# AdaLN transformer block with 16-head attention and three-layer feed-forward network

A Trainium2 kernel in raw Bass, and a series of changes to it. Each change is traced through the code, then its result is given.

The kernel streams eight batches through five engines; the stages work at batch offsets from -2 to 2, so every engine's program covers b from -2 to 9, with `Fori` over the middle batches. Q and K are split into three BF16 parts in `SQ` and `SK`, and SP copies them into the stacked rows of `QH` and `KH`, where three more rows carry the negated row maxima less one against rows of ones. PE forms `logits` in `SA` for the maxima, `scores` in `Z`, the product with V in `OP`, and all other products in `MB`. ScalarE, VectorE and Pool turn `Z` into a cubic in `cub`, and ScalarE takes the reciprocal of 2 minus it by Ln and Exp into the ring `prob`. Semaphores with counts that grow per batch order every reuse of a buffer; the transfers into `QH`, `KH`, `num` and `den` have one semaphore per group or per half.

## The inputs

The reference program's inputs, by name, type and shape:

~~~text
L0_attn_x: float32 [8, 512, 128]
L0_attn_w_qkv: float32 [384, 128]
L0_attn_w_out: float32 [128, 128]
L0_attn_b_out: float32 [128]
L0_ffn_k0: bool [256, 512]
L0_ffn_k1: bool [512, 512]
L0_ffn_k2: bool [512, 128]
L0_ffn_s0: float32 []
L0_ffn_s1: float32 []
L0_ffn_s2: float32 []
L0_c: float32 [8, 128]
L0_wmod: float32 [128, 768]
~~~

## The kernel

This version passes the check below.

~~~python
from contextlib import ExitStack
import concourse.bass as bass
from concourse import mybir
F32 = mybir.dt.float32
BF16 = mybir.dt.bfloat16
U8 = mybir.dt.uint8
ALU = mybir.AluOpType
ACT = mybir.ActivationFunctionType
AX_X = mybir.AxisListType.X
P = 128
B = 8
S = 512
D = 128
H = 16
HD = D // H
QUAD = 4
NQ = H // QUAD
TB = S // P
HALF = 2 * S
F = 512
KC = F // P
PARTS = 3
NROW = PARTS * PARTS * HD
EPS = 1e-5
LOADS = 11
SCALE = HD ** -0.5
PATHS = [("VAVD"[n % 4], "D") for n in range(H)]
P_RING = 8
F_RING = 2
LAG = 2
def before(kinds, n, h):
    return sum(PATHS[m][k] in kinds for m in range(H) for k in range(2) if (m, k) <= (n, h))
N_D = before("D", H, 0)
N_A = before("A", H, 0)
N_V = before("V", H, 0)
N_P = N_A + N_V
assert N_D % 2 == 0 and N_P % 2 == 0
MISC = [
    (0, 0, "hT", 1), (0, 1, "mT0", 0), (1, 0, "q", 1), (2, 0, "k", 1), (3, 0, "h2T", -2), (3, 1, "l0_0", -2),
    (4, 0, "l0_1", -2), (4, 1, "mT1", 0), (5, 0, "l0_2", -2), (5, 1, "l0_3", -2), (6, 1, "l1_0", -2),
    (7, 1, "l1_1", -2), (8, 1, "mT2", 0), (9, 0, "l1_2", -2), (10, 0, "proj", -1), (10, 1, "l1_3", -2),
    (11, 1, "x1", -1), (12, 1, "mT3", 1), (13, 0, "l2", -2), (14, 0, "v", 1), (14, 1, "y", -2),
]
def live(beta):
    return not isinstance(beta, int) or 0 <= beta < B
def adaln_block(nc, x, w_qkv, w_out, b_out, k0, k1, k2, s0, s1, s2, c, wmod, out):
    x_t = x.rearrange("b (t p) d -> p (b t) d", p=P)
    out_t = out.rearrange("b (t p) d -> p (b t) d", p=P)
    with ExitStack() as ctx:
        def sb(name, shape, dt=F32):
            return ctx.enter_context(nc.sbuf_tensor(name, shape, dt))
        def sem(name):
            return ctx.enter_context(nc.semaphore(name))
        Z = ctx.enter_context(nc.psum_tensor("Z", [P, 2, HALF], F32))
        SA = ctx.enter_context(nc.psum_tensor("SA", [P, 2, S], F32))
        OP = ctx.enter_context(nc.psum_tensor("OP", [P, S], F32))
        MB = ctx.enter_context(nc.psum_tensor("MB", [P, S], F32))
        MB4 = MB[:, :].rearrange("p (t d) -> p t d", t=TB)
        QH = sb("QH", [NROW + PARTS, H, S], BF16)
        KH = sb("KH", [NROW + PARTS, H, S], BF16)
        prob = sb("prob", [P, P_RING, TB * S])
        cub = sb("cub", [P, F_RING, 2, HALF])
        sq = sb("sq", [P, 2, HALF])
        zc = sb("zc", [P, 2, HALF])
        Vq = sb("Vq", [P, TB, H, 2 * HD])
        Vn = sb("Vn", [P, TB, H, HD])
        SQ = sb("SQ", [P, PARTS, S], BF16)
        SK = sb("SK", [P, PARTS, S], BF16)
        rem = sb("rem", [P, 2, S])
        mx = sb("mx", [P, 2, QUAD * TB])
        ms = sb("ms", [QUAD * TB, P])
        mrem = sb("mrem", [QUAD * TB, P])
        mp = sb("mp", [QUAD * TB, PARTS, P], BF16)
        OT = sb("OT", [P, 2, S])
        num = sb("num", [P, S])
        den = sb("den", [P, S])
        xa = sb("xa", [P, TB, D])
        xn = sb("xn", [P, TB, D])
        hT = sb("hT", [P, S])
        xb = sb("xb", [P, TB, D])
        z12 = sb("z12", [P, S])
        x1 = sb("x1", [P, TB, D])
        x1k = sb("x1k", [P, TB, D])
        x1n = sb("x1n", [P, TB, D])
        h2T = sb("h2T", [P, S])
        hid = [sb("hid0", [P, KC, S]), sb("hid1", [P, KC, S])]
        y = sb("y", [P, TB, D])
        wq = sb("wq", [P, D])
        wk = sb("wk", [P, D])
        wv = sb("wv", [P, D])
        wo = sb("wo", [P, D])
        W0 = sb("W0", [P, F])
        W1 = sb("W1", [P, KC, F])
        W2 = sb("W2", [P, KC, D])
        ident = sb("ident", [P, P])
        mod = sb("mod", [P, 8, B])
        gtmp = sb("gtmp", [P, 3, B])
        sv = sb("sv", [P, 3])
        bo = sb("bo", [P, 1])
        st1 = sb("st1", [P, TB, 6])
        mv1 = sb("mv1", [P, TB, 2])
        rs1 = sb("rs1", [P, TB])
        st2 = sb("st2", [P, TB, 6])
        mv2 = sb("mv2", [P, TB, 2])
        rs2 = sb("rs2", [P, TB])
        epst = sb("epst", [P, 1])
        stage = prob[:, 0, :]
        w_rows = stage[:, 0:4 * D].rearrange("p (k d) -> p k d", k=4)
        wm = stage[:, 512:512 + 6 * D]
        cT = stage[:, 1280:1280 + B]
        csil = stage[:, 1296:1296 + B]
        c_rows = stage[0:B, 1408:1408 + D]
        c_exp = stage[0:B, 1536:1536 + D]
        c_inv = stage[0:B, 1664:1664 + D]
        c_sil = stage[0:B, 1792:1792 + D]
        k_u8 = prob[:, 1, :].bitcast(U8)
        k0u = k_u8[:, 0:2 * F].rearrange("p (a n) -> p a n", a=2)
        k1u = k_u8[:, 1024:1024 + KC * F].rearrange("p (a n) -> p a n", a=KC)
        k2u = k_u8[:, 4096:4096 + KC * D].rearrange("p (a n) -> p a n", a=KC)
        s_ld = sem("s_ld")
        s_id = sem("s_id")
        s_apart = sem("s_apart")
        s_su_pe = sem("s_su_pe")
        s_su_v = sem("s_su_v")
        s_su_a = sem("s_su_a")
        s_su_g = sem("s_su_g")
        s_z = sem("s_z")
        s_sq = sem("s_sq")
        s_za = sem("s_za")
        s_zv = sem("s_zv")
        s_cv = sem("s_cv")
        s_q1 = sem("s_q1")
        s_cp = sem("s_cp")
        s_ln = sem("s_ln")
        s_p = sem("s_p")
        s_pv = sem("s_pv")
        s_a = sem("s_a")
        s_mx = sem("s_mx")
        s_ms = sem("s_ms")
        s_mp = sem("s_mp")
        s_mrow = [sem(f"s_mrow{g}") for g in range(NQ)]
        s_qk = [sem(f"s_qk{g}") for g in range(NQ)]
        s_ot = sem("s_ot")
        s_gat = [sem(f"s_gat{g}") for g in range(2)]
        s_vq = sem("s_vq")
        s_one = sem("s_one")
        s_made = {m[2]: sem("made_" + m[2]) for m in MISC}
        s_taken = {m[2]: sem("taken_" + m[2]) for m in MISC}
        s_part1 = sem("s_part1")
        s_part2 = sem("s_part2")
        s_part3 = sem("s_part3")
        s_xa = sem("s_xa")
        s_xb = sem("s_xb")
        s_st1 = sem("s_st1")
        s_mv1 = sem("s_mv1")
        s_ln1 = sem("s_ln1")
        s_rs1 = sem("s_rs1")
        s_xn = sem("s_xn")
        s_st2 = sem("s_st2")
        s_mv2 = sem("s_mv2")
        s_ln2 = sem("s_ln2")
        s_rs2 = sem("s_rs2")
        s_x1n = sem("s_x1n")
        s_x1k = sem("s_x1k")
        s_dln = sem("s_dln")
        s_dinv = sem("s_dinv")
        s_att = sem("s_att")
        s_out = sem("s_out")
        def need(eng, s, n):
            if not isinstance(n, int) or n > 0:
                eng.wait_ge(s, n)
        def apart(eng, b):
            if not isinstance(b, int):
                eng.sem_inc(s_apart)
        def z_taken(eng, b, n, h):
            kind = PATHS[n][h]
            s, per = {"D": (s_cv, N_D), "A": (s_za, N_A), "V": (s_zv, N_V)}[kind]
            need(eng, s, b * per + before(kind, n, h))
        def cubic_ready(eng, b, n, h):
            if PATHS[n][h] == "D":
                need(eng, s_cv, b * N_D + before("D", n, h))
            else:
                need(eng, s_cp, b * N_P + before("AV", n, h))
        def batches(body):
            def run(eng):
                for b in range(-2, 2):
                    body(b)
                with eng.Fori(2, B - 2) as b:
                    body(b)
                for b in range(B - 2, B + 2):
                    body(b)
            return run
        def col(i, b):
            return mod[:, i, bass.ds(b, 1)]
        block = ctx.enter_context(nc.Block())
        def pe_setup(pe):
            pe.wait_ge(s_id, 2)
            pe.wait_ge(s_ld, LOADS * 16)
            for i in range(4):
                mm = nc.tensor.transpose(MB4[:, i, :], w_rows[:, i, :], ident[:, :])
            mm.then_inc(s_su_pe, 1)
            pe.wait_ge(s_su_v, 9)
            nc.tensor.transpose(MB[:, 0:B], c_sil, ident[0:B, 0:B]).then_inc(s_su_pe, 1)
            pe.wait_ge(s_su_v, 10)
            for i in range(6):
                mm = nc.tensor.matmul(MB[:, 64 + i * B:64 + (i + 1) * B], wm[:, i * D:(i + 1) * D], csil,
                                      start=True, stop=True)
            mm.then_inc(s_su_pe, 1)
            pe.wait_ge(s_su_v, 19)
            pe.wait_ge(s_one, 2)
        def misc_prev(b, i):
            while True:
                i, b = (i - 1, b) if i else (len(MISC) - 1, b - 1)
                if live(b + MISC[i][3]):
                    return MISC[i][2], b + MISC[i][3]
                if isinstance(b, int) and b < -2:
                    return None
        def misc_product(pe, b, i):
            _, _, name, off = MISC[i]
            beta = b + off
            if not live(beta):
                return
            prev = misc_prev(b, i)
            if prev:
                need(pe, s_taken[prev[0]], prev[1] + 1)
            if name == "hT":
                pe.wait_ge(s_xn, beta + 1)
                for t in range(TB):
                    mm = nc.tensor.transpose(MB4[:, t, :], xn[:, t, :], ident[:, :])
            elif name[:2] == "mT":
                g = int(name[2])
                need(pe, s_mx, 64 * beta + 16 * ((g + 1) % NQ if name != "mT3" else 0) + 16)
                gg = (g + 1) % NQ
                mm = nc.tensor.transpose(MB[0:QUAD * TB, 0:P], mx[:, gg % 2, :], ident[:, :])
            elif name in "qk":
                pe.wait_ge(s_taken["hT"], beta + 1)
                mm = nc.tensor.matmul(MB[:, :], (wq if name == "q" else wk)[:, :], hT[:, :], start=True, stop=True)
            elif name == "v":
                for t in range(TB):
                    mm = nc.tensor.matmul(MB4[:, t, :], hT[:, t * P:(t + 1) * P], wv[:, :], start=True, stop=True)
            elif name == "proj":
                pe.wait_ge(s_att, beta + 1)
                mm = nc.tensor.matmul(MB[:, :], wo[:, :], num[:, :], start=True, stop=True)
            elif name == "x1":
                pe.wait_ge(s_taken["proj"], beta + 1)
                for t in range(TB):
                    mm = nc.tensor.transpose(MB4[:, t, :], z12[:, t * P:(t + 1) * P], ident[:, :])
            elif name == "h2T":
                pe.wait_ge(s_x1n, beta + 1)
                for t in range(TB):
                    mm = nc.tensor.transpose(MB4[:, t, :], x1n[:, t, :], ident[:, :])
            elif name[:2] == "l0":
                pe.wait_ge(s_taken["h2T"], beta + 1)
                m = int(name[3])
                mm = nc.tensor.matmul(MB[:, :], W0[:, m * P:(m + 1) * P], h2T[:, :], start=True, stop=True)
            elif name[:2] == "l1":
                for m in range(KC):
                    pe.wait_ge(s_taken[f"l0_{m}"], beta + 1)
                m = int(name[3])
                for kc in range(KC):
                    mm = nc.tensor.matmul(MB[:, :], W1[:, kc, m * P:(m + 1) * P], hid[0][:, kc, :],
                                          start=(kc == 0), stop=(kc == KC - 1))
            elif name == "l2":
                for m in range(KC):
                    pe.wait_ge(s_taken[f"l1_{m}"], beta + 1)
                for kc in range(KC):
                    mm = nc.tensor.matmul(MB[:, :], W2[:, kc, :], hid[1][:, kc, :],
                                          start=(kc == 0), stop=(kc == KC - 1))
            elif name == "y":
                pe.wait_ge(s_taken["l2"], beta + 1)
                for t in range(TB):
                    mm = nc.tensor.transpose(MB4[:, t, :], z12[:, t * P:(t + 1) * P], ident[:, :])
            mm.then_inc(s_made[name], 1)
        def pe_batch(pe, b):
            def scores(n, h):
                if not live(b):
                    return
                if n % QUAD == 0 and h == 0:
                    need(pe, s_mrow[n // QUAD], (b + 1) * PARTS * 16)
                if n:
                    z_taken(pe, b, n - 1, h)
                elif not isinstance(b, int) or b:
                    z_taken(pe, b - 1, H - 1, h)
                for t in range(2):
                    k0_ = (2 * h + t) * P
                    mm = nc.tensor.matmul(Z[:, h, t * S:(t + 1) * S], KH[:, n, k0_:k0_ + P], QH[:, n, :],
                                          start=True, stop=True)
                mm.then_inc(s_z, 1)
            def logits(n, qts):
                beta, g = (b, n // QUAD + 2) if n < 8 else (b + 1, n // QUAD - 2)
                if not live(beta):
                    return
                hh = QUAD * g + n % QUAD
                if n % QUAD == 0 and qts[0] == 0:
                    need(pe, s_qk[g], (beta + 1) * 2 * PARTS * PARTS * 16)
                for qt in qts:
                    i = 64 * beta + TB * hh + qt
                    need(pe, s_mx, i - 1)
                    nc.tensor.matmul(SA[:, qt % 2, :], QH[0:NROW, hh, qt * P:(qt + 1) * P], KH[0:NROW, hh, :],
                                     start=True, stop=True).then_inc(s_a, 1)
            def with_v(n):
                q = (n - LAG) // QUAD - 1
                tb = (n - LAG) % QUAD
                beta, g = (b, q) if q >= 0 else (b - 1, q + NQ)
                if not live(beta):
                    return
                if tb == 0:
                    need(pe, s_p, H * beta + QUAD * g + QUAD)
                    need(pe, s_vq, NQ * beta + g + 1)
                    need(pe, s_ot, NQ * beta + g)
                for j in range(QUAD):
                    hh = QUAD * g + j
                    mm = nc.tensor.matmul(OP[32 * j:32 * j + 2 * HD, :], Vq[:, tb, hh, :],
                                          prob[:, hh % P_RING, tb * S:(tb + 1) * S],
                                          start=(tb == 0), stop=(tb == TB - 1), skip_group_check=True)
                mm.then_inc(s_pv, 1)
            for n in range(H):
                scores(n, 0)
                logits(n, (0, 1))
                with_v(n)
                misc_at(pe, misc_product, b, n, 0)
                scores(n, 1)
                logits(n, (2, 3))
                misc_at(pe, misc_product, b, n, 1)
        def misc_at(eng, what, b, n, place):
            for i, m in enumerate(MISC):
                if m[:2] == (n, place):
                    what(eng, b, i)
        @block.tensor
        def _(pe):
            pe_setup(pe)
            batches(lambda b: pe_batch(pe, b))(nc.tensor)
        def act_setup(act):
            nc.scalar.preload_act_table_set("natural_log_exp_and_others")
            act.wait_ge(s_ld, LOADS * 16)
            nc.scalar.activation(c_exp, c_rows, ACT.Exp, scale=-1.0).then_inc(s_su_a, 1)
            act.wait_ge(s_su_v, 1)
        def act_batch(act, b):
            def from_z(n, h):
                if not live(b) or PATHS[n][h] == "V":
                    return
                need(act, s_z, 2 * H * b + 2 * n + h + 1)
                if PATHS[n][h] == "D":
                    i = before("D", n, h)
                    need(act, s_cv, b * N_D + i - 2)
                    nc.scalar.activation(sq[:, (i - 1) % 2, :], Z[:, h, :], ACT.Square)\
                        .then_inc(s_sq, 1)
                else:
                    i = before("AV", n, h)
                    need(act, s_cp, b * N_P + i - 2)
                    nc.scalar.activation(zc[:, (i - 1) % 2, :], Z[:, h, :], ACT.Copy).then_inc(s_za, 1)
            def log_of(n):
                beta, m = (b, n - 1) if n else (b - 1, H - 1)
                if live(beta):
                    cubic_ready(act, beta, m, 0)
                    cubic_ready(act, beta, m, 1)
                    nc.scalar.activation(cub[:, m % F_RING], cub[:, m % F_RING], ACT.Ln, scale=-1.0,
                                         bias=2.0).then_inc(s_ln, 1)
            def exp_of(n):
                beta, m = (b, n - 1) if n else (b - 1, H - 1)
                if live(beta):
                    need(act, s_ln, H * beta + m + 1)
                    need(act, s_pv, QUAD * (NQ * beta + m // QUAD - 1))
                    nc.scalar.activation(prob[:, m % P_RING, :], cub[:, m % F_RING].rearrange("p a n -> p (a n)"),
                                         ACT.Exp, scale=-1.0).then_inc(s_p, 1)
            def misc(n, place):
                def at(step, where, beta):
                    return (n, place) == (step, where) and live(beta)
                if at(0, 0, b + 1):
                    act.wait_ge(s_made["hT"], b + 2)
                    need(act, s_made["v"], b + 1)
                    nc.scalar.activation(hT[:, :], MB[:, :], ACT.Identity, scale=col(1, b + 1), bias=col(0, b + 1))\
                        .then_inc(s_taken["hT"], 1)
                for i, (step, name, dst) in enumerate(((1, "q", SQ), (2, "k", SK))):
                    if at(step, 0, b + 1):
                        act.wait_ge(s_made[name], b + 2)
                        for g in range(NQ):
                            need(act, s_qk[g], (b + 1) * 2 * PARTS * PARTS * 16)
                        nc.scalar.activation(dst[:, 0, :], MB[:, :], ACT.Copy, scale=SCALE if name == "q" else 1.0)\
                            .then_inc(s_part1, 1)
                if at(3, 0, b - 2):
                    act.wait_ge(s_made["h2T"], b - 1)
                    need(act, s_made["l0_3"], b - 2)
                    nc.scalar.activation(h2T[:, :], MB[:, :], ACT.Identity, scale=col(4, b - 2), bias=col(3, b - 2))\
                        .then_inc(s_taken["h2T"], 1)
                if at(7, 1, b - 1):
                    for g in range(2):
                        act.wait_ge(s_gat[g], b * NQ * QUAD * 16)
                    nc.scalar.activation(den[:, :], den[:, :], ACT.Ln).then_inc(s_dln, 1)
                if at(8, 0, b - 1):
                    act.wait_ge(s_dln, b)
                    nc.scalar.activation(den[:, :], den[:, :], ACT.Exp, scale=-1.0).then_inc(s_dinv, 1)
                if at(9, 0, b + 2):
                    act.wait_ge(s_mv1, b + 3)
                    need(act, s_xn, b + 2)
                    nc.scalar.activation(rs1[:, :], mv1[:, :, 1], ACT.Ln, bias=epst[:, 0:1]).then_inc(s_ln1, 1)
                if at(9, 1, b + 2):
                    act.wait_ge(s_ln1, b + 3)
                    nc.scalar.activation(rs1[:, :], rs1[:, :], ACT.Exp, scale=-0.5).then_inc(s_rs1, 1)
                if at(13, 1, b - 1):
                    act.wait_ge(s_mv2, b)
                    need(act, s_x1n, b - 1)
                    nc.scalar.activation(rs2[:, :], mv2[:, :, 1], ACT.Ln, bias=epst[:, 0:1]).then_inc(s_ln2, 1)
                if at(14, 0, b - 1):
                    act.wait_ge(s_ln2, b)
                    nc.scalar.activation(rs2[:, :], rs2[:, :], ACT.Exp, scale=-0.5).then_inc(s_rs2, 1)
            for n in range(H):
                from_z(n, 0)
                log_of(n)
                misc(n, 0)
                from_z(n, 1)
                exp_of(n)
                misc(n, 1)
        @block.scalar
        def _(act):
            act_setup(act)
            batches(lambda b: act_batch(act, b))(nc.scalar)
        def dve_setup(dve):
            nc.vector.memset(epst[:, :], EPS).then_inc(s_su_v, 1)
            nc.vector.memset(OP[:, :], 0.0)
            nc.vector.memset(KH[64:NROW + PARTS, :, :], 1.0).then_inc(s_one, 1)
            dve.wait_ge(s_ld, LOADS * 16)
            nc.vector.tensor_tensor(W0[:, :], k0u[:, 0, :], k0u[:, 1, :], ALU.subtract).then_inc(s_su_v, 1)
            nc.vector.tensor_scalar(W1[:, :, :], k1u, 2.0, -1.0, ALU.mult, ALU.add)
            nc.vector.tensor_scalar(W2[:, :, :], k2u, 2.0, -1.0, ALU.mult, ALU.add)
            dve.wait_ge(s_su_v, 2)
            nc.vector.tensor_scalar(W0[:, :], W0[:, :], 2.0, None, ALU.mult).then_inc(s_su_v, 1)
            dve.wait_ge(s_su_a, 1)
            nc.vector.tensor_scalar(c_exp, c_exp, 1.0, None, ALU.add).then_inc(s_su_v, 1)
            dve.wait_ge(s_su_v, 4)
            nc.vector.reciprocal(c_inv, c_exp).then_inc(s_su_v, 1)
            dve.wait_ge(s_su_v, 5)
            nc.vector.tensor_tensor(c_sil, c_rows, c_inv, ALU.mult).then_inc(s_su_v, 1)
            dve.wait_ge(s_su_pe, 1)
            for i, w in enumerate((wq, wk)):
                nc.vector.tensor_copy(w[:, :].rearrange("p (g d j) -> p g d j", g=NQ, d=HD),
                                      MB4[:, i, :].rearrange("p (g j d) -> p g d j", g=NQ, d=HD))\
                    .then_inc(s_su_v, 1)
            nc.vector.tensor_copy(wv[:, :], MB4[:, 2, :])
            nc.vector.tensor_copy(wo[:, :], MB4[:, 3, :]).then_inc(s_su_v, 1)
            dve.wait_ge(s_su_pe, 2)
            nc.vector.tensor_copy(csil, MB[:, 0:B]).then_inc(s_su_v, 1)
            dve.wait_ge(s_su_pe, 3)
            M6 = MB[:, 64:64 + 6 * B].rearrange("p (i b) -> p i b", i=6)
            nc.vector.tensor_copy(mod[:, 0:6, :], M6).then_inc(s_su_v, 1)
            dve.wait_ge(s_su_v, 11)
            for i in (1, 4):
                nc.vector.tensor_scalar(mod[:, i, :], mod[:, i, :], 1.0, None, ALU.add)
            for n, i in enumerate((2, 5)):
                nc.vector.tensor_scalar(gtmp[:, 0, :], mod[:, i, :], 0.0, 2.0, ALU.is_ge, ALU.mult)
                nc.vector.tensor_scalar(gtmp[:, 1, :], mod[:, i, :], -1.0, None, ALU.mult).then_inc(s_su_v, 1)
                dve.wait_ge(s_su_v, 12 + 3 * n)
                nc.vector.tensor_tensor(gtmp[:, 2, :], gtmp[:, 1, :], mod[:, i, :], ALU.max).then_inc(s_su_v, 1)
                dve.wait_ge(s_su_v, 13 + 3 * n)
                nc.vector.tensor_scalar(gtmp[:, 2, :], gtmp[:, 2, :], 0.25, None, ALU.max)
                nc.vector.tensor_scalar(gtmp[:, 0, :], gtmp[:, 0, :], -1.0, None, ALU.add).then_inc(s_su_v, 1)
                dve.wait_ge(s_su_v, 14 + 3 * n)
                nc.vector.tensor_tensor(mod[:, i, :], gtmp[:, 0, :], gtmp[:, 2, :], ALU.mult).then_inc(s_su_g, 1)
                dve.wait_ge(s_su_g, n + 1)
            nc.vector.tensor_scalar(mod[:, 5, :], mod[:, 5, :], sv[:, 2:3], None, ALU.mult)
            nc.vector.tensor_scalar(mod[:, 6, :], mod[:, 2, :], bo[:, 0:1], None, ALU.mult).then_inc(s_su_v, 1)
            nc.vector.tensor_scalar(sv[:, 0:2], sv[:, 0:2], 2.0, None, ALU.mult).then_inc(s_su_v, 1)
            dve.wait_ge(s_su_v, 19)
        def dve_batch(dve, b):
            def from_z(n, h):
                if not live(b) or PATHS[n][h] == "A":
                    return
                if PATHS[n][h] == "D":
                    i = before("D", n, h)
                    need(dve, s_sq, b * N_D + i)
                    need(dve, s_p, H * b + n + 1 - F_RING)
                    nc.vector.scalar_tensor_tensor(cub[:, n % F_RING, h, :], sq[:, (i - 1) % 2, :], 3.0, Z[:, h, :],
                                                   ALU.add, ALU.mult).then_inc(s_cv, 1)
                else:
                    i = before("AV", n, h)
                    need(dve, s_z, 2 * H * b + 2 * n + h + 1)
                    need(dve, s_cp, b * N_P + i - 2)
                    nc.vector.tensor_copy(zc[:, (i - 1) % 2, :], Z[:, h, :]).then_inc(s_zv, 1)
            def maxima(n, qts):
                beta, g = (b, n // QUAD + 2) if n < 8 else (b + 1, n // QUAD - 2)
                if not live(beta):
                    return
                j = n % QUAD
                for qt in qts:
                    need(dve, s_a, 64 * beta + TB * (QUAD * g + j) + qt + 1)
                    if j == 0 and qt == 0:
                        gg = (g + 2) % NQ
                        name = f"mT{(gg - 1) % NQ}"
                        need(dve, s_made[name], beta if g < 2 else beta + 1)
                    nc.vector.tensor_reduce(mx[:, g % 2, j * TB + qt:j * TB + qt + 1], SA[:, qt % 2, :], AX_X, ALU.max)\
                        .then_inc(s_mx, 1)
            def relu_of(name, beta):
                layer, m = int(name[1]), int(name[3])
                dve.wait_ge(s_made[name], beta + 1)
                last = "l1_3" if layer == 0 else "l2"
                if m == 0:
                    need(dve, s_made[last], beta)
                nc.vector.tensor_scalar(hid[layer][:, m, :], MB[:, :], sv[:, layer:layer + 1], 0.0, ALU.mult, ALU.max)\
                    .then_inc(s_taken[name], 1)
            def misc(n, place):
                def at(step, where, beta):
                    return (n, place) == (step, where) and live(beta)
                for g, (step, beta) in enumerate(((0, b), (4, b), (8, b), (12, b + 1))):
                    if at(step, 1, beta):
                        gg = (g + 1) % NQ
                        dve.wait_ge(s_made[f"mT{g}"], beta + 1)
                        need(dve, s_mp, 4 * (NQ * beta + gg))
                        nc.vector.tensor_scalar(ms[:, :], MB[0:QUAD * TB, 0:P], -1.0, -1.0, ALU.mult, ALU.add)\
                            .then_inc(s_taken[f"mT{g}"], 1)
                for i, (step, name, src, scale) in enumerate(((1, "q", SQ, SCALE), (2, "k", SK, 1.0))):
                    if at(step, 1, b + 1):
                        dve.wait_ge(s_part1, 2 * (b + 1) + i + 1)
                        need(dve, s_part3, 2 * b + i + 1)
                        nc.vector.scalar_tensor_tensor(rem[:, i, :], MB[:, :], scale, src[:, 0, :],
                                                       ALU.mult, ALU.subtract).then_inc(s_taken[name], 1)
                for step, where, name in ((3, 1, "l0_0"), (4, 0, "l0_1"), (5, 0, "l0_2"), (5, 1, "l0_3"),
                                          (7, 0, "l1_0"), (8, 0, "l1_1"), (9, 1, "l1_2"), (11, 0, "l1_3")):
                    if at(step, where, b - 2):
                        relu_of(name, b - 2)
                if n % QUAD == (LAG + QUAD - 1) % QUAD and place == 1:
                    q = (n - LAG) // QUAD - 1
                    beta, g = (b, q) if q >= 0 else (b - 1, q + NQ)
                    if live(beta):
                        i = NQ * beta + g
                        dve.wait_ge(s_pv, QUAD * (i + 1))
                        need(dve, s_gat[g % 2], (2 * beta + g // 2) * 2 * QUAD * 16)
                        nc.vector.tensor_copy(OT[:, g % 2, :], OP[:, :]).then_inc(s_ot, 1)
                if at(6, 0, b + 2):
                    dve.wait_ge(s_xa, 16 * (b + 3))
                    for t in range(TB):
                        bn = nc.vector.bn_stats(st1[:, t, :], xa[:, t, :])
                    bn.then_inc(s_st1, 1)
                if at(7, 1, b + 2):
                    dve.wait_ge(s_st1, b + 3)
                    need(dve, s_xn, b + 2)
                    apart(dve, b)
                    for t in range(TB):
                        bn = nc.vector.bn_aggr(mv1[:, t, :], st1[:, t, :])
                    bn.then_inc(s_mv1, 1)
                if at(10, 0, b - 1):
                    dve.wait_ge(s_made["proj"], b)
                    need(dve, s_made["y"], b - 2)
                    nc.vector.tensor_scalar(z12[:, :], MB[:, :], col(2, b - 1), col(6, b - 1), ALU.mult, ALU.add)\
                        .then_inc(s_taken["proj"], 1)
                if at(11, 1, b - 1):
                    dve.wait_ge(s_made["x1"], b)
                    dve.wait_ge(s_xb, 16 * b)
                    need(dve, s_x1k, b - 1)
                    need(dve, s_x1n, b - 1)
                    nc.vector.tensor_tensor(x1[:, :, :], MB4, xb[:, :, :], ALU.add).then_inc(s_taken["x1"], 1)
                if at(12, 0, b - 1):
                    dve.wait_ge(s_taken["x1"], b)
                    for t in range(TB):
                        bn = nc.vector.bn_stats(st2[:, t, :], x1[:, t, :])
                    bn.then_inc(s_st2, 1)
                if at(13, 0, b - 1):
                    dve.wait_ge(s_st2, b)
                    need(dve, s_x1n, b - 1)
                    apart(dve, b)
                    for t in range(TB):
                        bn = nc.vector.bn_aggr(mv2[:, t, :], st2[:, t, :])
                    bn.then_inc(s_mv2, 1)
                if at(13, 1, b - 2):
                    dve.wait_ge(s_made["l2"], b - 1)
                    need(dve, s_made["x1"], min(b, B) if isinstance(b, int) else b)
                    nc.vector.tensor_scalar(z12[:, :], MB[:, :], col(5, b - 2), None, ALU.mult)\
                        .then_inc(s_taken["l2"], 1)
                if at(14, 0, b + 1):
                    dve.wait_ge(s_made["v"], b + 2)
                    need(dve, s_vq, NQ * (b + 1))
                    nc.vector.tensor_copy(Vn[:, :, :, :].rearrange("p t h d -> p t (h d)"), MB4)\
                        .then_inc(s_taken["v"], 1)
                if at(14, 1, b - 2):
                    dve.wait_ge(s_made["y"], b - 1)
                    need(dve, s_x1k, b - 1)
                    need(dve, s_out, 16 * (b - 2))
                    nc.vector.tensor_tensor(y[:, :, :], MB4, x1k[:, :, :], ALU.add).then_inc(s_taken["y"], 1)
            for n in range(H):
                from_z(n, 0)
                maxima(n, (0, 1))
                misc(n, 0)
                from_z(n, 1)
                maxima(n, (2, 3))
                misc(n, 1)
        @block.vector
        def _(dve):
            dve_setup(dve)
            batches(lambda b: dve_batch(dve, b))(nc.vector)
        def pool_setup(pool):
            nc.gpsimd.memset(ident[:, :], 0.0).then_inc(s_id, 1)
            pool.wait_ge(s_id, 1)
            nc.gpsimd.affine_select(out=ident[:, :], in_=ident[:, :], compare_op=ALU.not_equal, fill=1.0, base=0,
                                    pattern=[[-1, P]], channel_multiplier=1).then_inc(s_id, 1)
            nc.gpsimd.memset(Vq[:, :, :, HD:2 * HD], 1.0).then_inc(s_one, 1)
        def pool_batch(pool, b):
            def from_z(n, h):
                if not live(b) or PATHS[n][h] == "D":
                    return
                i = before("AV", n, h)
                if PATHS[n][h] == "A":
                    need(pool, s_za, b * N_A + before("A", n, h))
                else:
                    need(pool, s_zv, b * N_V + before("V", n, h))
                need(pool, s_p, H * b + n + 1 - F_RING)
                zz, cc = zc[:, (i - 1) % 2, :], cub[:, n % F_RING, h, :]
                nc.gpsimd.tensor_tensor(cc, zz, zz, ALU.mult).then_inc(s_q1, 1)
                need(pool, s_q1, 2 * (b * N_P + i) - 1)
                apart(pool, b)
                nc.gpsimd.tensor_scalar(cc, cc, 1.0, 3.0, ALU.mult, ALU.add).then_inc(s_q1, 1)
                need(pool, s_q1, 2 * (b * N_P + i))
                nc.gpsimd.tensor_tensor(cc, cc, zz, ALU.mult).then_inc(s_cp, 1)
            def normalise(beta, src, mv, rs, dst, s_rs, s_free, s_done, free):
                pool.wait_ge(s_rs, beta + 1)
                need(pool, s_free, free)
                apart(pool, beta)
                for t in range(TB):
                    last = nc.gpsimd.tensor_scalar(dst[:, t, :], src[:, t, :], mv[:, t, 0:1], rs[:, t:t + 1],
                                                   ALU.subtract, ALU.mult)
                last.then_inc(s_done, 1)
            def v_in(beta, g):
                if live(beta):
                    i = NQ * beta + g
                    pool.wait_ge(s_taken["v"], beta + 1)
                    need(pool, s_pv, QUAD * (i + 1 - NQ))
                    apart(pool, beta)
                    hs = slice(QUAD * g, QUAD * (g + 1))
                    nc.gpsimd.tensor_copy(Vq[:, :, hs, 0:HD], Vn[:, :, hs, :]).then_inc(s_vq, 1)
            def misc(n, place):
                def at(step, where, beta):
                    return (n, place) == (step, where) and live(beta)
                for i, (step, dst) in enumerate(((2, SQ), (3, SK))):
                    if at(step, 0, b + 1):
                        k = 2 * (b + 1) + i + 1
                        pool.wait_ge(s_taken["qk"[i]], b + 2)
                        apart(pool, b)
                        nc.gpsimd.tensor_scalar(dst[:, 1, :], rem[:, i, :], 1.0, 0.0, ALU.mult, ALU.add)\
                            .then_inc(s_part2, 1)
                        pool.wait_ge(s_part2, k)
                        nc.gpsimd.tensor_tensor(dst[:, 2, :], rem[:, i, :], dst[:, 1, :], ALU.subtract)\
                            .then_inc(s_part3, 1)
                for g, (step, beta) in enumerate(((1, b), (5, b), (9, b), (13, b + 1))):
                    if at(step, 0, beta):
                        gg = (g + 1) % NQ
                        k = 4 * (NQ * beta + gg)
                        pool.wait_ge(s_taken[f"mT{g}"], beta + 1)
                        need(pool, s_mrow[(gg - 1) % NQ], (beta + (gg > 0)) * PARTS * 16)
                        apart(pool, b)
                        nc.gpsimd.tensor_scalar(mp[:, 0, :], ms[:, :], 1.0, 0.0, ALU.mult, ALU.add).then_inc(s_mp, 1)
                        pool.wait_ge(s_mp, k + 1)
                        nc.gpsimd.tensor_tensor(mrem[:, :], ms[:, :], mp[:, 0, :], ALU.subtract)\
                            .then_inc(s_mp, 1)
                        pool.wait_ge(s_mp, k + 2)
                        apart(pool, b)
                        nc.gpsimd.tensor_scalar(mp[:, 1, :], mrem[:, :], 1.0, 0.0, ALU.mult, ALU.add).then_inc(s_mp, 1)
                        pool.wait_ge(s_mp, k + 3)
                        nc.gpsimd.tensor_tensor(mp[:, 2, :], mrem[:, :], mp[:, 1, :], ALU.subtract)\
                            .then_inc(s_mp, 1)
                if at(8, 1, b - 1):
                    pool.wait_ge(s_dinv, b)
                    nc.gpsimd.tensor_tensor(num[:, :], num[:, :], den[:, :], ALU.mult)\
                        .then_inc(s_att, 1)
                if at(10, 1, b + 2):
                    normalise(b + 2, xa, mv1, rs1, xn, s_rs1, s_made["hT"], s_xn, b + 2)
                if at(0, 0, b - 2) :
                    pool.wait_ge(s_taken["x1"], b - 1)
                    need(pool, s_taken["y"], b - 2)
                    apart(pool, b)
                    nc.gpsimd.tensor_scalar(x1k[:, :, :], x1[:, :, :], 1.0, 0.0, ALU.mult, ALU.add).then_inc(s_x1k, 1)
                if at(14, 1, b - 1):
                    normalise(b - 1, x1, mv2, rs2, x1n, s_rs2, s_made["h2T"], s_x1n, b - 1)
                if (n, place) == (3, 1):
                    v_in(b, 2)
                if (n, place) == (6, 0):
                    v_in(b, 3)
                if (n, place) == (15, 1):
                    v_in(b + 1, 0)
                    v_in(b + 1, 1)
            for n in range(H):
                from_z(n, 0)
                misc(n, 0)
                from_z(n, 1)
                misc(n, 1)
        @block.gpsimd
        def _(pool):
            pool_setup(pool)
            batches(lambda b: pool_batch(pool, b))(nc.gpsimd)
        def sp_setup(sp):
            sp.dma_start(w_rows[:, 0:3, :], w_qkv.rearrange("(k p) d -> p k d", p=P)).then_inc(s_ld, 16)
            sp.dma_start(w_rows[:, 3, :], w_out).then_inc(s_ld, 16)
            sp.dma_start(c_rows, c).then_inc(s_ld, 16)
            sp.dma_start(wm, wmod).then_inc(s_ld, 16)
            sp.dma_start(k0u, k0.rearrange("(a p) n -> p a n", p=P)).then_inc(s_ld, 16)
            sp.dma_start(k1u, k1.rearrange("(a p) n -> p a n", p=P)).then_inc(s_ld, 16)
            sp.dma_start(k2u, k2.rearrange("(a p) n -> p a n", p=P)).then_inc(s_ld, 16)
            sp.dma_start(bo[:, :], b_out.rearrange("(d a) -> d a", a=1)).then_inc(s_ld, 16)
            for i, s in enumerate((s0, s1, s2)):
                sp.dma_start(sv[:, i:i + 1], s.partition_broadcast(P)).then_inc(s_ld, 16)
        def sp_need(sp, b, s, n):
            need(sp, s, n)
            apart(sp, b)
        def sp_batch(sp, b):
            for g in range(NQ):
                beta, gg = (b, NQ - 1) if g == 0 else (b + 1, g - 1)
                if live(beta):
                    sp_need(sp, b, s_part3, 2 * beta + 2)
                    sp_need(sp, b, s_z, 2 * QUAD * (NQ * (beta - 1) + gg + 1))
                    if isinstance(beta, int) and beta == 0 and gg == 0:
                        sp.wait_ge(s_one, 2)
                    rows = slice(32 * gg, 32 * gg + 32)
                    heads = slice(QUAD * gg, QUAD * gg + QUAD)
                    for a in range(PARTS):
                        for c_ in range(PARTS):
                            r = (PARTS * a + c_) * HD
                            sp.dma_start(QH[r:r + HD, heads, :], SQ[rows, a, :]).then_inc(s_qk[gg], 16)
                            sp.dma_start(KH[r:r + HD, heads, :], SK[rows, c_, :]).then_inc(s_qk[gg], 16)
                if g == 0 and live(b + 2):
                    sp_need(sp, b, s_xn, b + 2)
                    sp.dma_start(xa[:, :, :], x_t[:, bass.ds((b + 2) * TB, TB), :]).then_inc(s_xa, 16)
                beta, gg = (b, g + 1) if g < NQ - 1 else (b + 1, 0)
                if live(beta):
                    sp_need(sp, b, s_mp, 4 * (NQ * beta + gg + 1))
                    for a in range(PARTS):
                        sp.dma_start(QH[NROW + a:NROW + a + 1, QUAD * gg:QUAD * gg + QUAD, :], mp[:, a, :])\
                            .then_inc(s_mrow[gg], 16)
                if g == 2 and live(b - 1):
                    sp_need(sp, b, s_taken["x1"], b - 1)
                    sp.dma_start(xb[:, :, :], x_t[:, bass.ds((b - 1) * TB, TB), :]).then_inc(s_xb, 16)
                beta, gg = (b, g - 2) if g >= 2 else (b - 1, g + 2)
                if live(beta):
                    sp_need(sp, b, s_ot, NQ * beta + gg + 1)
                    if gg == 0:
                        sp_need(sp, b, s_made["proj"], beta)
                    for j in range(QUAD):
                        r = 32 * gg + HD * j
                        sp.dma_start(num[r:r + HD, :], OT[32 * j:32 * j + HD, gg % 2, :]).then_inc(s_gat[gg % 2], 16)
                        sp.dma_start(den[r:r + HD, :], OT[32 * j + HD:32 * j + 2 * HD, gg % 2, :]).then_inc(s_gat[gg % 2], 16)
                if g == 3 and live(b - 2):
                    sp_need(sp, b, s_taken["y"], b - 1)
                    sp.dma_start(out_t[:, bass.ds((b - 2) * TB, TB), :], y[:, :, :]).then_inc(s_out, 16)
        @block.sync
        def _(sp):
            sp_setup(sp)
            batches(lambda b: sp_batch(sp, b))(nc.sync)
            sp.wait_ge(s_out, 16 * B)
_INS = ["L0_attn_x", "L0_attn_w_qkv", "L0_attn_w_out", "L0_attn_b_out", "L0_ffn_k0", "L0_ffn_k1", "L0_ffn_k2",
        "L0_ffn_s0", "L0_ffn_s1", "L0_ffn_s2", "L0_c", "L0_wmod"]
def kernel(**inputs):
    import numpy as np
    import concourse.bacc as bacc
    from concourse.bass_utils import run_bass_kernel_spmd
    nc = bacc.Bacc("TRN2", target_bir_lowering=False, num_devices=1)
    arrays, args = {}, []
    for name in _INS:
        a = np.ascontiguousarray(inputs[name])
        if a.ndim == 0:
            a = a.reshape(1)
        arrays[name] = a
        args.append(nc.dram_tensor(name, a.shape, mybir.dt.from_np(a.dtype), kind="ExternalInput").ap())
    out = nc.dram_tensor("out", (B, S, D), F32, kind="ExternalOutput").ap()
    adaln_block(nc, *args, out)
    r = run_bass_kernel_spmd(nc, [arrays], core_ids=[0])
    return r.results[0]["out"]
~~~

## The check

Each version is built for the chip and then run in the instruction-level simulator with its race detector on. The run must end, and the outputs must be finite and agree with the reference within bounds. A version can fail by a data race (a PSUM bank conflict among them), a semaphore race, a deadlock, NaN or inf, wrong values, a read of memory that it has not written, or a refusal by the build. The simulator fills memory that was never written with NaN and refuses most reads of bytes that still belong to an earlier tile.

## Change 1, to the kernel above

~~~diff
--- before.py
+++ after.py
@@ -21,6 +21,7 @@
 KC = F // P
 PARTS = 3
 NROW = PARTS * PARTS * HD
+MROW = 96
 EPS = 1e-5
 LOADS = 11
 SCALE = HD ** -0.5
@@ -56,8 +57,8 @@
         OP = ctx.enter_context(nc.psum_tensor("OP", [P, S], F32))
         MB = ctx.enter_context(nc.psum_tensor("MB", [P, S], F32))
         MB4 = MB[:, :].rearrange("p (t d) -> p t d", t=TB)
-        QH = sb("QH", [NROW + PARTS, H, S], BF16)
-        KH = sb("KH", [NROW + PARTS, H, S], BF16)
+        QH = sb("QH", [P, H, S], BF16)
+        KH = sb("KH", [P, H, S], BF16)
         prob = sb("prob", [P, P_RING, TB * S])
         cub = sb("cub", [P, F_RING, 2, HALF])
         sq = sb("sq", [P, 2, HALF])
@@ -144,6 +145,7 @@
         s_gat = [sem(f"s_gat{g}") for g in range(2)]
         s_vq = sem("s_vq")
         s_one = sem("s_one")
+        s_ones_k = sem("s_ones_k")
         s_made = {m[2]: sem("made_" + m[2]) for m in MISC}
         s_taken = {m[2]: sem("taken_" + m[2]) for m in MISC}
         s_part1 = sem("s_part1")
@@ -183,9 +185,9 @@
                 need(eng, s_cp, b * N_P + before("AV", n, h))
         def batches(body):
             def run(eng):
-                for b in range(-2, 2):
+                for b in range(-2, 3):
                     body(b)
-                with eng.Fori(2, B - 2) as b:
+                with eng.Fori(3, B - 2) as b:
                     body(b)
                 for b in range(B - 2, B + 2):
                     body(b)
@@ -207,7 +209,8 @@
                                       start=True, stop=True)
             mm.then_inc(s_su_pe, 1)
             pe.wait_ge(s_su_v, 19)
-            pe.wait_ge(s_one, 2)
+            pe.wait_ge(s_one, 3)
+            pe.wait_ge(s_ones_k, 1)
         def misc_prev(b, i):
             while True:
                 i, b = (i - 1, b) if i else (len(MISC) - 1, b - 1)
@@ -335,6 +338,9 @@
             act.wait_ge(s_ld, LOADS * 16)
             nc.scalar.activation(c_exp, c_rows, ACT.Exp, scale=-1.0).then_inc(s_su_a, 1)
             act.wait_ge(s_su_v, 1)
+            act.wait_ge(s_one, 2)
+            ones = KH[MROW:MROW + PARTS, :, :]
+            nc.scalar.activation(ones, ones, ACT.Identity, bias=1.0).then_inc(s_ones_k, 1)
         def act_batch(act, b):
             def from_z(n, h):
                 if not live(b) or PATHS[n][h] == "V":
@@ -418,7 +424,6 @@
         def dve_setup(dve):
             nc.vector.memset(epst[:, :], EPS).then_inc(s_su_v, 1)
             nc.vector.memset(OP[:, :], 0.0)
-            nc.vector.memset(KH[64:NROW + PARTS, :, :], 1.0).then_inc(s_one, 1)
             dve.wait_ge(s_ld, LOADS * 16)
             nc.vector.tensor_tensor(W0[:, :], k0u[:, 0, :], k0u[:, 1, :], ALU.subtract).then_inc(s_su_v, 1)
             nc.vector.tensor_scalar(W1[:, :, :], k1u, 2.0, -1.0, ALU.mult, ALU.add)
@@ -591,6 +596,8 @@
             pool.wait_ge(s_id, 1)
             nc.gpsimd.affine_select(out=ident[:, :], in_=ident[:, :], compare_op=ALU.not_equal, fill=1.0, base=0,
                                     pattern=[[-1, P]], channel_multiplier=1).then_inc(s_id, 1)
+            for t in (QH, KH):
+                nc.gpsimd.memset(t[:, :, :].bitcast(F32), 0.0).then_inc(s_one, 1)
             nc.gpsimd.memset(Vq[:, :, :, HD:2 * HD], 1.0).then_inc(s_one, 1)
         def pool_batch(pool, b):
             def from_z(n, h):
@@ -720,7 +727,7 @@
                 if live(beta):
                     sp_need(sp, b, s_mp, 4 * (NQ * beta + gg + 1))
                     for a in range(PARTS):
-                        sp.dma_start(QH[NROW + a:NROW + a + 1, QUAD * gg:QUAD * gg + QUAD, :], mp[:, a, :])\
+                        sp.dma_start(QH[MROW + a:MROW + a + 1, QUAD * gg:QUAD * gg + QUAD, :], mp[:, a, :])\
                             .then_inc(s_mrow[gg], 16)
                 if g == 2 and live(b - 1):
                     sp_need(sp, b, s_taken["x1"], b - 1)
~~~

The change widens QH and KH to 128 partitions, moves the maxima rows to MROW = 96, zeroes both tiles on Pool, builds KH's ones on ScalarE, and peels one more batch. Two things are to be checked: whether s_one at 2 means that both QH and KH are zeroed before SP and ScalarE write them, and whether rows 72–95 and 99–127 add nothing in scores.

`for t in (QH, KH):` in `pool_setup` issues two memsets, each with one increment of `s_one`, and the `Vq` memset gives the third and last. The GPSIMD Engine Reference of the Trainium skill has an instruction complete only when all eight cores are done, and each core works strictly in order, so counts 1, 2 and 3 stand for QH, KH and Vq. ScalarE waits for 2 before it adds 1.0 to `KH[96:99]`. SP waits for 2 before its first copies, at `beta == 0 and gg == 0`, and its row-96 copies come after those. PE asks for 3 and for `s_ones_k` at 1; both arrive.

`scores` contracts 128 rows. SP writes rows 0–71 of both tiles and rows 96–98 of QH, and ScalarE leaves 0 + 1 in rows 96–98 of KH. Rows 72–95 and 99–127 keep 0.0 in both tiles, so each adds 0 × 0. `logits` still reads rows 0–71. The batches -2..2, 3..5 and 6..9 cover each index once.

Verdict: it passes the check.

Result: the version passed the check.

## Change 2, on top of change 1

~~~diff
--- before.py
+++ after.py
@@ -209,8 +209,7 @@
                                       start=True, stop=True)
             mm.then_inc(s_su_pe, 1)
             pe.wait_ge(s_su_v, 19)
-            pe.wait_ge(s_one, 3)
-            pe.wait_ge(s_ones_k, 1)
+            pe.wait_ge(s_one, 2)
         def misc_prev(b, i):
             while True:
                 i, b = (i - 1, b) if i else (len(MISC) - 1, b - 1)
@@ -299,7 +298,7 @@
                 for qt in qts:
                     i = 64 * beta + TB * hh + qt
                     need(pe, s_mx, i - 1)
-                    nc.tensor.matmul(SA[:, qt % 2, :], QH[0:NROW, hh, qt * P:(qt + 1) * P], KH[0:NROW, hh, :],
+                    nc.tensor.matmul(SA[:, qt % 2, :], QH[0:MROW, hh, qt * P:(qt + 1) * P], KH[0:MROW, hh, :],
                                      start=True, stop=True).then_inc(s_a, 1)
             def with_v(n):
                 q = (n - LAG) // QUAD - 1
~~~

The change lowers PE's setup wait on s_one from 3 to 2, drops its wait on s_ones_k, and lets logits contract over MROW rows instead of NROW. Two things are to be checked: whether ScalarE's write of ones to KH[96:99] is ordered before the first read in scores, and whether Pool's ones in Vq[:, :, :, HD:2 * HD] are ordered before the first read in with_v.

`act_setup` issues the activation on `KH[MROW:MROW + PARTS, :, :]` before anything in `act_batch`, and ScalarE's queue is strict FIFO. In batch -1 ScalarE writes `hT` and raises `s_taken["hT"]` to 1. PE's `q` product of that batch stands behind `pe.wait_ge(s_taken["hT"], beta + 1)`, a wait for 1. The first live `scores` is in batch 0, so PE has by then passed a ScalarE completion that lies behind the ones. `logits` begins earlier but stops at row 95: rows 0–71 of group g stand behind `s_qk[g]`, at 288 for batch 0, and rows 72–95 are the zeros that `s_one` at 2 covers, adding 0 × 0.

`Vq[:, :, :, HD:2 * HD]` is filled by the last memset of `pool_setup`. The first live `with_v` is n = 6 of batch 0, with tb = 0, and it waits for `s_vq` at 1. That increment belongs to `v_in(b + 1, 0)` in batch -1, a 128-partition copy behind the memset. Each Q7 core works in order and the copy completes only when all eight are done, so the ones have landed.

Verdict: it passes the check.

Result: the version passed the check.

## Change 3, to the kernel above

~~~diff
--- before.py
+++ after.py
@@ -138,10 +138,10 @@
         s_mx = sem("s_mx")
         s_ms = sem("s_ms")
         s_mp = sem("s_mp")
-        s_mrow = [sem(f"s_mrow{g}") for g in range(NQ)]
-        s_qk = [sem(f"s_qk{g}") for g in range(NQ)]
+        s_mrow = sem("s_mrow")
+        s_qk = sem("s_qk")
         s_ot = sem("s_ot")
-        s_gat = [sem(f"s_gat{g}") for g in range(2)]
+        s_gat = sem("s_gat")
         s_vq = sem("s_vq")
         s_one = sem("s_one")
         s_made = {m[2]: sem("made_" + m[2]) for m in MISC}
@@ -276,7 +276,7 @@
                 if not live(b):
                     return
                 if n % QUAD == 0 and h == 0:
-                    need(pe, s_mrow[n // QUAD], (b + 1) * PARTS * 16)
+                    need(pe, s_mrow, (NQ * b + n // QUAD + 1) * PARTS * 16)
                 if n:
                     z_taken(pe, b, n - 1, h)
                 elif not isinstance(b, int) or b:
@@ -292,7 +292,7 @@
                     return
                 hh = QUAD * g + n % QUAD
                 if n % QUAD == 0 and qts[0] == 0:
-                    need(pe, s_qk[g], (beta + 1) * 2 * PARTS * PARTS * 16)
+                    need(pe, s_qk, (NQ * beta + g + 1) * 2 * PARTS * PARTS * 16)
                 for qt in qts:
                     i = 64 * beta + TB * hh + qt
                     need(pe, s_mx, i - 1)
@@ -374,8 +374,7 @@
                 for i, (step, name, dst) in enumerate(((1, "q", SQ), (2, "k", SK))):
                     if at(step, 0, b + 1):
                         act.wait_ge(s_made[name], b + 2)
-                        for g in range(NQ):
-                            need(act, s_qk[g], (b + 1) * 2 * PARTS * PARTS * 16)
+                        need(act, s_qk, (b + 1) * NQ * 2 * PARTS * PARTS * 16)
                         nc.scalar.activation(dst[:, 0, :], MB[:, :], ACT.Copy, scale=SCALE if name == "q" else 1.0)\
                             .then_inc(s_part1, 1)
                 if at(3, 0, b - 2):
@@ -384,8 +383,7 @@
                     nc.scalar.activation(h2T[:, :], MB[:, :], ACT.Identity, scale=col(4, b - 2), bias=col(3, b - 2))\
                         .then_inc(s_taken["h2T"], 1)
                 if at(7, 1, b - 1):
-                    for g in range(2):
-                        act.wait_ge(s_gat[g], b * NQ * QUAD * 16)
+                    act.wait_ge(s_gat, b * NQ * 2 * QUAD * 16)
                     nc.scalar.activation(den[:, :], den[:, :], ACT.Ln).then_inc(s_dln, 1)
                 if at(8, 0, b - 1):
                     act.wait_ge(s_dln, b)
@@ -523,7 +521,7 @@
                     if live(beta):
                         i = NQ * beta + g
                         dve.wait_ge(s_pv, QUAD * (i + 1))
-                        need(dve, s_gat[g % 2], (2 * beta + g // 2) * 2 * QUAD * 16)
+                        need(dve, s_gat, (i - 1) * 2 * QUAD * 16)
                         nc.vector.tensor_copy(OT[:, g % 2, :], OP[:, :]).then_inc(s_ot, 1)
                 if at(6, 0, b + 2):
                     dve.wait_ge(s_xa, 16 * (b + 3))
@@ -643,7 +641,7 @@
                         gg = (g + 1) % NQ
                         k = 4 * (NQ * beta + gg)
                         pool.wait_ge(s_taken[f"mT{g}"], beta + 1)
-                        need(pool, s_mrow[(gg - 1) % NQ], (beta + (gg > 0)) * PARTS * 16)
+                        need(pool, s_mrow, (NQ * beta + gg) * PARTS * 16)
                         apart(pool, b)
                         nc.gpsimd.tensor_scalar(mp[:, 0, :], ms[:, :], 1.0, 0.0, ALU.mult, ALU.add).then_inc(s_mp, 1)
                         pool.wait_ge(s_mp, k + 1)
@@ -711,8 +709,8 @@
                     for a in range(PARTS):
                         for c_ in range(PARTS):
                             r = (PARTS * a + c_) * HD
-                            sp.dma_start(QH[r:r + HD, heads, :], SQ[rows, a, :]).then_inc(s_qk[gg], 16)
-                            sp.dma_start(KH[r:r + HD, heads, :], SK[rows, c_, :]).then_inc(s_qk[gg], 16)
+                            sp.dma_start(QH[r:r + HD, heads, :], SQ[rows, a, :]).then_inc(s_qk, 16)
+                            sp.dma_start(KH[r:r + HD, heads, :], SK[rows, c_, :]).then_inc(s_qk, 16)
                 if g == 0 and live(b + 2):
                     sp_need(sp, b, s_xn, b + 2)
                     sp.dma_start(xa[:, :, :], x_t[:, bass.ds((b + 2) * TB, TB), :]).then_inc(s_xa, 16)
@@ -721,7 +719,7 @@
                     sp_need(sp, b, s_mp, 4 * (NQ * beta + gg + 1))
                     for a in range(PARTS):
                         sp.dma_start(QH[NROW + a:NROW + a + 1, QUAD * gg:QUAD * gg + QUAD, :], mp[:, a, :])\
-                            .then_inc(s_mrow[gg], 16)
+                            .then_inc(s_mrow, 16)
                 if g == 2 and live(b - 1):
                     sp_need(sp, b, s_taken["x1"], b - 1)
                     sp.dma_start(xb[:, :, :], x_t[:, bass.ds((b - 1) * TB, TB), :]).then_inc(s_xb, 16)
@@ -732,8 +730,8 @@
                         sp_need(sp, b, s_made["proj"], beta)
                     for j in range(QUAD):
                         r = 32 * gg + HD * j
-                        sp.dma_start(num[r:r + HD, :], OT[32 * j:32 * j + HD, gg % 2, :]).then_inc(s_gat[gg % 2], 16)
-                        sp.dma_start(den[r:r + HD, :], OT[32 * j + HD:32 * j + 2 * HD, gg % 2, :]).then_inc(s_gat[gg % 2], 16)
+                        sp.dma_start(num[r:r + HD, :], OT[32 * j:32 * j + HD, gg % 2, :]).then_inc(s_gat, 16)
+                        sp.dma_start(den[r:r + HD, :], OT[32 * j + HD:32 * j + 2 * HD, gg % 2, :]).then_inc(s_gat, 16)
                 if g == 3 and live(b - 2):
                     sp_need(sp, b, s_taken["y"], b - 1)
                     sp.dma_start(out_t[:, bass.ds((b - 2) * TB, TB), :], y[:, :, :]).then_inc(s_out, 16)
~~~

The change replaces the lists of semaphores s_mrow, s_qk and s_gat by one semaphore each and rewrites their waits as cumulative counts over all groups. Two things are to be checked: whether the count on s_gat before OT is overwritten proves that the earlier gathers from that half have landed, and whether the count on s_qk in logits proves that all of group g's copies have landed.

VectorE's copy of group i into `OT[:, g % 2, :]` waits for `s_gat` at (i - 1) * 128, eight gathers of 16 per group. The first positive wait is i = 2, in batch 1 at n = 1, for 128. SP issues group 0's gathers and then group 1's in batch 0 with no wait on `s_gat` between. Group 1's increments can stand in for a late gather of group 0, so 128 does not prove that half 0 was read.

A group of Q and K copies is 18 transfers, 288 counts. In batch -1 SP issues group 0 at g = 1 and group 1 at g = 2; `s_part3` at 2 is already met, and the `s_z` count is 8 * (-4 + 2) = -16, no wait. PE's `logits` at n = 8 waits for 288. By the Trainium skill's DMA: Bandwidth & Descriptors, completion is not FIFO per issuing engine: 17 copies of group 0 give 272 and one of group 1 gives 16. PE can pass with a copy outstanding, a semaphore race on `s_qk`, met two batches before `s_gat`.

Verdict: it fails with a semaphore race.

Result: the version failed with a semaphore race.

~~~text
SemaphoreRace: PE (I-81) waits for semaphore $122 s_qk >= 288, which can be met by SP (I-6576) (incremented it to 16), SP (I-6577) (incremented it to 32), SP (I-6578) (incremented it to 48), SP (I-6579) (incremented it to 64), SP (I-6580) (incremented it to 80), SP (I-6581) (incremented it to 96), SP (I-6582) (incremented it to 112), SP (I-6583) (incremented it to 128), SP (I-6584) (incremented it to 144), SP (I-6585) (incremented it to 160), SP (I-6586) (incremented it to 176), SP (I-6587) (incremented it to 192), SP (I-6588) (incremented it to 208), SP (I-6589) (incremented it to 224), SP (I-6590) (incremented it to 240), SP (I-6591) (incremented it to 256), SP (I-6592) (incremented it to 272), SP (I-6593) (incremented it to 288) and also by SP (I-6579) (incremented it to 64), SP (I-6580) (incremented it to 80), SP (I-6581) (incremented it to 96), SP (I-6582) (incremented it to 112), SP (I-6583) (incremented it to 128), SP (I-6584) (incremented it to 144), SP (I-6585) (incremented it to 160), SP (I-6586) (incremented it to 176), SP (I-6587) (incremented it to 192), SP (I-6588) (incremented it to 208), SP (I-6589) (incremented it to 224), SP (I-6590) (incremented it to 240), SP (I-6591) (incremented it to 256), SP (I-6592) (incremented it to 272), SP (I-6593) (incremented it to  [cut]
~~~
